# A change to a kernel

A Trainium2 kernel in raw Bass. Each change is traced through the code before it is run; then its result is given, and at the end why.

## The inputs

From the reference program:

~~~python
kernel_name = 'mk_gnn_ffn_d2_gnn_r8_9b8248'
~~~

The reference program's inputs, by name, type and shape:

~~~text
x: float32 [6250, 256]
src: int32 [100000]
dst: int32 [100000]
edge_attr_128: float32 [100000, 128]
L0_gnn_W: float32 [256, 8, 32]
L0_gnn_att_src: float32 [8, 32]
L0_gnn_att_dst: float32 [8, 32]
L0_gnn_bias: float32 [256]
L0_ffn_gamma: float32 [256]
L0_ffn_beta: float32 [256]
L0_ffn_Wr: float32 [256, 8]
L0_ffn_br: float32 [8]
L0_ffn_W1: float32 [8, 256, 512]
L0_ffn_b1: float32 [8, 512]
L0_ffn_W2: float32 [8, 512, 256]
L0_ffn_b2: float32 [8, 256]
L1_gnn_W_edge: float32 [128, 256]
L1_gnn_b_edge: float32 [256]
L1_gnn_W1: float32 [256, 256]
L1_gnn_b1: float32 [256]
L1_gnn_W2: float32 [256, 256]
L1_gnn_b2: float32 [256]
L1_gnn_eps: float32 []
L1_gnn_gamma: float32 [256]
L1_gnn_beta: float32 [256]
L1_ffn_router_w1: float32 [256, 128]
L1_ffn_router_b1: float32 [128]
L1_ffn_router_w2: float32 [128, 6]
L1_ffn_router_b2: float32 [6]
L1_ffn_expert_w1: float32 [6, 256, 256]
L1_ffn_expert_b1: float32 [6, 256]
L1_ffn_expert_w2: float32 [6, 256, 256]
L1_ffn_expert_b2: float32 [6, 256]
L1_ffn_expert_w3: float32 [6, 256, 256]
L1_ffn_expert_b3: float32 [6, 256]
~~~

## The kernel

This version passes the check below. Parts that the changes do not touch are left out, as marked.

~~~python
import concourse.bass as bass
from concourse import mybir
from contextlib import ExitStack
fp32 = mybir.dt.float32
bf16 = mybir.dt.bfloat16
i32 = mybir.dt.int32
u32 = mybir.dt.uint32
ALU = mybir.AluOpType
ACT = mybir.ActivationFunctionType
AX = mybir.AxisListType
P = 128
N = 6250
D = 256
KD = D // P
E = 100000
HEADS = 8
HD = D // HEADS
# ... lines 18 to 24 left out
CB = 8
# ... lines 26 to 34 left out
HC = CB // 2
# ... lines 36 to 38 left out
GN = GT * P
PARTS = 3
GN_BITS = GN.bit_length() - 1
RT = 7
# ... lines 43 to 45 left out
HW = HD + 1
MSG = HEADS * HW
SC = 2 * CB
# ... lines 49 to 59 left out
def gather_semaphore(nc, mem, name):
    return mem.top.enter_context(nc.semaphore(name))
# ... lines 62 to 67 left out
    mem.used = []
# ... lines 69 to 74 left out
    before = eng.snap(further + body)
# ... lines 76 to 78 left out
def phase_load(nc, mem, a):
    with ExitStack() as ctx:
        sem = lambda n: new_semaphore(nc, mem, ctx, n)
        zeroed, made, loaded = sem("ld_zeroed"), sem("ld_made"), sem("ld_loaded")
# ... lines 83 to 121 left out
def phase_edges(nc, mem, a):
    with ExitStack() as ctx:
        sb = lambda n, s, d=fp32: ctx.enter_context(nc.sbuf_tensor(n, s, d))
        sem = lambda n: new_semaphore(nc, mem, ctx, n)
# ... lines 126 to 162 left out
        def _(sp):
# ... lines 164 to 175 left out
            sp.dma_start(raw_next[0:rows, CQ - 1, :],
                         a["dst"][whole + 1:whole + 1 + rows * P].rearrange("(p e) -> p e", e=P)).then_inc(loaded, 16)
            sp.dma_start(raw_next[rows:rows + 1, CQ - 1, 0:E % P - 1],
                         a["dst"][whole + 1 + rows * P:E].unsqueeze(0)).then_inc(loaded, 16)
            sp.wait_ge(step, 6)
            sp.dma_start(mem.reset_flat[0:1].unsqueeze(0), first_reset[:, :]).then_inc(stored, 16)
# ... lines 182 to 190 left out
            sp.dma_start(flat[:, :, :], mem.range_flat[:, :].unsqueeze(0)).then_inc(back, 16)
# ... lines 192 to 198 left out
            sp.dma_start(mem.flags[:, :, :].rearrange("o k w -> o (k w)"),
                         mem.flags_flat[:, :].rearrange("k w -> (k w)").unsqueeze(0)).then_inc(flags_in, 16)
        @block.vector
        def _(dve):
# ... lines 203 to 212 left out
            nc.vector.tensor_scalar(real_min[:, :, :], dstf[:, :, :], 0.0, float(NT * P), ALU.is_lt, ALU.mult).then_inc(step, 1)
# ... lines 214 to 223 left out
            nc.vector.tensor_tensor(falls[:, :, :], falls[:, :, :], real_next[:, :, :], ALU.mult).then_inc(next_step, 1)
            nc.vector.tensor_scalar(reset[:, :, :], reset[:, :, :], -BIG, None, ALU.mult).then_inc(step, 1)
# ... lines 226 to 230 left out
            nc.vector.tensor_scalar(mem.general_steps[:, :], unsorted[:, :], float(NB), None, ALU.mult).then_inc(next_step, 1)
# ... lines 232 to 240 left out
            for src, dst in ((srcf, mem.src_idx), (dstf, mem.dst_e)):
                for q in range(CQ):
# ... lines 243 to 245 left out
                    nc.vector.tensor_copy(dst[:, q * P:q * P + w], ps[:, n_tr % 2, 0:w]).then_inc(ev, 1)
# ... lines 247 to 264 left out
            nc.vector.tensor_scalar(in_order[:, :], unsorted[:, :], -1.0, 1.0, ALU.mult, ALU.add).then_inc(ends_step, 1)
# ... lines 266 to 270 left out
            for h in range(2):
                at = slice(h * HEADS // 2, (h + 1) * HEADS // 2)
                nc.vector.tensor_copy(chain[:, 0, at, 1:SC], any_end[:, 0, 0:SC - 1].unsqueeze(1)
                                      .to_broadcast([NS, HEADS // 2, SC - 1])).then_inc(ends_step, 1)
                nc.vector.tensor_copy(chain[:, 1, at, 1:SC], any_end[:, 1, SC - 1:0:-1].unsqueeze(1)
                                      .to_broadcast([NS, HEADS // 2, SC - 1])).then_inc(ends_step, 1)
# ... lines 277 to 279 left out
            nc.vector.tensor_scalar(mem.flags[:, :, 2], mem.flags[:, :, 2], in_order[:, 0:1], None, ALU.mult).then_inc(ends_step, 1)
# ... lines 281 to 297 left out
def layernorm_stats(nc, mem, name, src, first=None):
    with ExitStack() as ctx:
        sb = lambda n, s: ctx.enter_context(nc.sbuf_tensor(f"{name}_{n}", s, fp32))
        sem = lambda n: new_semaphore(nc, mem, ctx, f"{name}_{n}")
# ... lines 302 to 309 left out
        def _(dve):
# ... lines 311 to 319 left out
            nc.vector.tensor_scalar(mem.mean[:, :], total[:, :], 0.5, None, ALU.mult).then_inc(step, 1)
            nc.vector.scalar_tensor_tensor(diff[:, :], diff[:, :], 0.25, diff[:, :],
                                           op0=ALU.mult, op1=ALU.mult).then_inc(step, 1)
            dve.wait_ge(step, NT + 5)
            nc.vector.scalar_tensor_tensor(var[:, :], m2[:, :], 1.0 / D, diff[:, :],
                                           op0=ALU.mult, op1=ALU.add).then_inc(step, 1)
# ... lines 326 to 334 left out
def phase_project(nc, mem, a):
    WN = MSG + HEADS
    with ExitStack() as ctx:
        sb = lambda n, s: ctx.enter_context(nc.sbuf_tensor(f"pj_{n}", s, fp32))
        sem = lambda n: new_semaphore(nc, mem, ctx, f"pj_{n}")
# ... lines 340 to 346 left out
        ps_t = ctx.enter_context(nc.psum_tensor("pj_pst", [P, KD, GN], fp32))
# ... lines 348 to 350 left out
        h_done, h_taken, a_taken, cleared = sem("h_done"), sem("h_taken"), sem("a_taken"), sem("cleared")
# ... lines 352 to 355 left out
        def _(pool):
            pool.memset(mem.acc[:, :, :], 0.0).then_inc(cleared, 1)
            pool.wait_ge(cleared, 1)
# ... lines 359 to 364 left out
        def _(sp):
            for k in range(KD):
                sp.dma_start(Wh(k)[:, :, 0:HD], a["L0_gnn_W"][k * P:(k + 1) * P, :, :]).then_inc(w_in, 16)
# ... lines 368 to 380 left out
        def _(dve):
            dve.wait_ge(w_in, 64)
            for k in range(KD):
                for w in range(2):
                    nc.vector.tensor_tensor(prod[:, k, w, :].rearrange("p (h d) -> p h d", d=HD), Wh(k)[:, :, 0:HD],
                                            att[:, w, :].rearrange("p (h d) -> p h d", d=HD), ALU.mult).then_inc(prods, 1)
# ... lines 387 to 391 left out
            def apply(g, s, i, nt):
                dve.wait_ge(tr_done, g + 1)
                for j in range(nt):
                    t = g * GT + j
                    nc.vector.tensor_scalar(xs[:, s, j, :], tile_at(mem.X, t), col(mem.mean, t), col(mem.rstd, t),
                                            ALU.subtract, ALU.mult).then_inc(xs_ready, 1)
# ... lines 398 to 426 left out
        def _(act):
            act.sem_inc(h_taken, 2)
            act.sem_inc(hs_free, 2)
            def group(g, s, i, nt):
# ... lines 431 to 434 left out
                for j in range(nt):
                    t = g * GT + j
                    act.wait_ge(h_done, t + 1)
                    nc.scalar.activation(hs[:, s, j, :], ps_h[:, j % 2, 0:WN], ACT.Copy).then_inc(h_taken, 1)
# ... lines 439 to 460 left out
def phase_node_scores(nc, mem):
    with ExitStack() as ctx:
        sb = lambda n, s, d=fp32: ctx.enter_context(nc.sbuf_tensor(f"ns_{n}", s, d))
        sem = lambda n: new_semaphore(nc, mem, ctx, f"ns_{n}")
        both = sb("both", [P, NT, 2 * HEADS])
# ... lines 466 to 491 left out
        def _(dve):
            nc.vector.memset(best_src[:, :, :], -BIG).then_inc(start, 1)
            dve.wait_ge(start, 1)
            def body(b):
                first, count, before = pairs_loop(dve, mem, b)
                for j in range(CB):
                    c = b * CB + j
                    nc.vector.tensor_copy(ends[:, 0, :], cols(mem.src_idx, c, 1).to_broadcast([P, P])).then_inc(ends_ready, 1)
                    nc.vector.tensor_copy(ends[:, 1, :], cols(mem.dst_e, c, 1).to_broadcast([P, P])).then_inc(ends_ready, 1)
# ... lines 501 to 515 left out
                    with dve.Fori(0, count) as r:
                        q, t = before * CB + count * j + r, tile_of(first, r)
# ... lines 518 to 521 left out
                        nc.vector.tensor_scalar(outside[:, :], inside[:, :], BIG, -BIG, ALU.mult, ALU.add).then_inc(step, 1)
                        dve.wait_ge(step, q * STEPS + 2)
                        nc.vector.tensor_tensor(cand[:, :, :], rows[:, :, :],
                                                outside[:, :].unsqueeze(1).to_broadcast([P, HEADS, P]), ALU.add).then_inc(step, 1)
# ... lines 526 to 535 left out
            nc.vector.scalar_tensor_tensor(limit, limit, NEG_SLOPE, limit, op0=ALU.mult, op1=ALU.max).then_inc(split, 1)
            dve.wait_ge(split, 3)
            left = both[:, :, :]
            for k in range(PARTS):
                part = mem.parts[:, :, k * 2 * HEADS:(k + 1) * 2 * HEADS]
                nc.vector.tensor_copy(part, left).then_inc(split, 1)
                dve.wait_ge(split, 2 * k + 4)
                if k < PARTS - 1:
                    nc.vector.tensor_tensor(rest[:, k, :, :], left, part, ALU.subtract).then_inc(split, 1)
# ... lines 545 to 547 left out
        def _(pe):
            def body(b):
                for j in range(CB):
                    c = b * CB + j
# ... lines 552 to 564 left out
def phase_attention(nc, mem, acc):
    LEAD = 3
    with ExitStack() as ctx:
        sb = lambda n, s, d=fp32: ctx.enter_context(nc.sbuf_tensor(f"at_{n}", s, d))
        sem = lambda n: new_semaphore(nc, mem, ctx, f"at_{n}")
        msg = mem.room[:, :].rearrange("p (s c f) -> p s c f", s=SLOTS, c=SC)
        member = [sb(f"member{k}", [P, CB, P]) for k in range(3)]
        member_t = sb("member_t", [P, RING_T * EB], bf16)
        dst_row = sb("dst_row", [P, 2, EB])
        zeros = sb("zeros", [P, CB * PT], bf16)
# ... lines 575 to 577 left out
        score, shift, above = sb("score", [P, HEADS, SC]), sb("shift", [P, HEADS, SC]), sb("above", [P, HEADS, SC])
        run_f, run_b, run_to, run_max = (sb(n, [P, P]) for n in ("run_f", "run_b", "run_to", "run_max"))
        carry_row, carry_col = sb("carry_row", [1, 2, HEADS, SC]), sb("carry_col", [P, 2])
        bound = sb("bound", [1, 2, HEADS])
        early, fall, scale, scale_1 = (sb(n, [1, HEADS]) for n in ("early", "fall", "scale", "scale_1"))
        ps_a = ctx.enter_context(nc.psum_tensor("at_ps", [P, 3, 512], fp32))
        ps_s = ctx.enter_context(nc.psum_tensor("at_pss", [P, 2, 512], fp32))
        ps_t = ctx.enter_context(nc.psum_tensor("at_pst", [P, 512], fp32))
        ps_c = ctx.enter_context(nc.psum_tensor("at_psc", [P, 512], fp32))
        ps_r = ctx.enter_context(nc.psum_tensor("at_psr", [P, 512], fp32))
        made, marked, spread, taken = sem("made"), sem("marked"), sem("spread"), sem("taken")
        scored, turned, scanned, crossed = sem("scored"), sem("turned"), sem("scanned"), sem("crossed")
        chained, carried, carry_in, turned_back = sem("chained"), sem("carried"), sem("carry_in"), sem("turned_back")
        shifted, weighted, msg_done = sem("shifted"), sem("weighted"), sem("msg_done")
        scale_in, scale_ready, scale_spread, rescaled = sem("scale_in"), sem("scale_ready"), sem("scale_spread"), sem("rescaled")
        first_ready, first_read, first_summed, first_out = \
            sem("first_ready"), sem("first_read"), sem("first_summed"), sem("first_out")
        more_ready, more_read, more_summed, more_out = sem("more_ready"), sem("more_read"), sem("more_summed"), sem("more_out")
        slot_read = sem("slot_read")
        landed = [gather_semaphore(nc, mem, "at_landed" + str(s)) for s in range(SLOTS)]
        reset_in = [sem(f"reset_in{s}") for s in range(2)]
        chain_in = [sem(f"chain_in{s}") for s in range(2)]
        dst_in = [sem(f"dst_in{s}") for s in range(2)]
# ... lines 601 to 606 stand in the diff
        def heads_first(tile, h0):
            return tile[:, :, h0:h0 + HEADS].rearrange("p c h -> p h c")
        def weight_col(s):
            return msg[:, s, :, :].rearrange("p c (h w) -> p h c w", w=HW)[:, :, :, HD]
# ... lines 611 to 619 left out
        def has(n, k):
            return not isinstance(k, int) or k + n < NS
# ... lines 622 to 626 left out
        def _(sp):
            for k in range(NS):
# ... lines 629 to 641 left out
                sp.dma_start(chain_reset[:, k % 2, :], mem.chain_flat[k, :].unsqueeze(0)).then_inc(chain_in[k % 2], 16)
# ... lines 643 to 653 left out
        @block.vector
        def _(dve):
            dve.sem_inc(spread, RING_T)
            dve.sem_inc(first_read, 2)
# ... lines 658 to 666 stand in the diff
            def mark_t(k, s, i):
                for p in range(2):
                    b = 2 * k + p
                    first, count, before = pairs_loop(dve, mem, b)
# ... lines 671 to 676 left out
            def take_spread(k, s):
                for p in range(2):
                    ins = nc.vector.tensor_reduce(of_dst[:, s % 2, p * CB:(p + 1) * CB, :],
                                                  ps_s[:, p, 0:CB * PT].rearrange("p (c k h) -> p c h k", c=CB, k=PARTS),
                                                  AX.X, ALU.add)
                ins.then_inc(taken, 1)
            def scores(k, s, i):
                dve.wait_ge(landed[s], 16 * SC * (i + 1))
                dve.wait_ge(taken, k + 1)
                if not isinstance(k, int) or k > 0:
# ... lines 687 to 690 left out
                nc.vector.scalar_tensor_tensor(score[:, :, :], score[:, :, :], NEG_SLOPE, score[:, :, :],
                                               op0=ALU.mult, op1=ALU.max).then_inc(scored, 1)
# ... lines 693 to 705 left out
            def flag(k, w):
                return mem.flags[0:1, k, w:w + 1] if isinstance(k, int) else \
                    mem.flags[0:1, bass.ds(k, 1), w:w + 1].rearrange("o k w -> o (k w)")
            def carry_over(k, s, i):
# ... lines 710 to 715 left out
                nc.vector.tensor_scalar(fall[:, :], fall[:, :], 0.0, flag(k, 2), ALU.min, ALU.mult).then_inc(chained, 1)
                nc.vector.scalar_tensor_tensor(bound[:, 0, :], carry_row[:, 0, :, SC - 1], flag(k, 0), edge_of[0],
                                               op0=ALU.add, op1=ALU.max).then_inc(chained, 1)
            def scan_edges(k, s, i):
                dve.wait_ge(carry_in, k + 1)
                nc.vector.tensor_tensor_scan(run_to[:, :], resets[:, s % 2, 0, :], turn, carry_col[:, 0:1],
                                             ALU.add, ALU.max).then_inc(scanned, 1)
                dve.wait_ge(scanned, 4 * k + 3)
                nc.vector.tensor_tensor_scan(run_max[:, ::-1], resets[:, s % 2, 1, ::-1], run_to[:, ::-1], carry_col[:, 1:2],
                                             ALU.add, ALU.max).then_inc(scanned, 1)
            def shift_scores(k, s, i):
                dve.wait_ge(turned_back, k + 1)
                nc.vector.tensor_tensor(above[:, :, :], turn_back.rearrange("p (h c) -> p h c", c=SC),
                                        heads_first(of_dst[:, s % 2, :, :], HEADS), ALU.max).then_inc(shifted, 1)
                dve.wait_ge(shifted, 2 * k + 1)
                nc.vector.tensor_tensor(shift[:, :, :], score[:, :, :], above[:, :, :], ALU.subtract).then_inc(shifted, 1)
            def scale_less_one(k):
                dve.wait_ge(scale_in, k + 1)
                nc.vector.tensor_scalar(scale_1[:, :], scale[:, :], 1.0, None, ALU.subtract).then_inc(scale_ready, 1)
            def mark_first(k, p):
                b = 2 * k + p
                pairs = body_pairs(dve, mem, b)
                dve.wait_ge(first_read, b + 1)
# ... lines 739 to 748 stand in the diff
                dve.wait_ge(first_out, 2 * k + 2)
                dve.wait_ge(more_out, further + 1)
                of_tile = tile_at(acc, first).rearrange("p (h w) -> p h w", w=HW)
                nc.vector.scalar_tensor_tensor(of_tile, ps_r[:, 0:HEADS].unsqueeze(2).to_broadcast([P, HEADS, HW]), 1.0, of_tile,
                                               op0=ALU.add, op1=ALU.mult).then_inc(rescaled, 1)
            def mark_further(k, p, pairs):
                first, count, _, further = pairs
                with dve.If(count > 1):
                    with dve.Fori(1, count) as r:
                        dve.wait_ge(more_read, further + r)
                        mark(member[2], 2 * k + p, tile_of(first, r)).then_inc(more_ready, 1)
# ... lines 760 to 772 left out
            def body(k, s, i):
# ... lines 774 to 776 left out
                pairs0 = mark_first(k, 0)
# ... lines 778 to 782 left out
                pairs1 = mark_first(k, 1)
                weigh(k, s, 1)
                if has(1, k):
                    scan_step(*nxt)
                    carry_over(*nxt)
                rescale(k, pairs0)
                weigh(k, s, 2)
                if has(1, k):
                    scan_edges(*nxt)
                weigh(k, s, 3)
                if has(1, k):
                    shift_scores(*nxt)
                    scale_less_one(k + 1)
                mark_further(k, 0, pairs0)
                mark_further(k, 1, pairs1)
                if has(LEAD, k):
                    mark_t(*later(LEAD, k, s, i))
# ... lines 800 to 806 stand in the diff
                    if p == 0:
                        pe.wait_ge(taken, k)
                    ins = nc.tensor.matmul(ps_s[:, p, 0:CB * PT], zeros[:, 0:P], zeros[:, :],
                                           start=True, stop=False, skip_group_check=True)
# ... lines 811 to 813 left out
                    with pe.Fori(0, count) as r:
                        q, t = before + r, tile_of(first, r)
                        pe.wait_ge(marked, q + 1)
                        for j in range(CB):
# ... lines 818 to 823 left out
            def cross_chunks(k):
                pe.wait_ge(scanned, 4 * k + 2)
                nc.tensor.matmul(ps_c[0:1, 0:VW], run_f[:, P - 1:P], mem.perm[:, 0, :], start=True, stop=False, skip_group_check=True)
                nc.tensor.matmul(ps_c[0:1, VW:2 * VW], run_b[:, 0:1], mem.perm[:, 1, :], start=True, stop=False, skip_group_check=True)
                heads = ps_c[0:1, 0:2 * VW].rearrange("p (w v) -> p w v", v=VW)[:, :, 0:P]\
# ... lines 829 to 831 left out
            def carry_columns(k):
                pe.wait_ge(chained, CHAINED * k + 2)
                for w in range(2):
                    ins = nc.tensor.matmul(ps_t[:, 2 * P + w:2 * P + w + 1], carry_row[:, w, :, :].rearrange("p h c -> p (h c)"),
                                           mem.ones[0:1, 0:1], start=True, stop=True)
                ins.then_inc(carried, 1)
            def turn_max(k):
                pe.wait_ge(scanned, 4 * k + 4)
                nc.tensor.transpose(turn_back, run_max[:, :], mem.ident[:, :]).then_inc(turned_back, 1)
            def spread_scale(k):
                pe.wait_ge(scale_ready, k + 1)
                pe.wait_ge(first_ready, 2 * k + 1)
                nc.tensor.matmul(ps_r[:, 0:HEADS], member[0][0:1, 0, :], scale_1[:, :], start=True, stop=True).then_inc(scale_spread, 1)
            def products(which, k, s, p, half):
                for j in range(half * HC, (half + 1) * HC):
                    c = p * CB + j
                    ins = nc.tensor.matmul(ps_a[:, which, 0:MSG], member[which][:, j, :], msg[:, s, c, :], start=(j == 0), stop=False)
                return ins
            def first_half(k, s, p, half):
# ... lines 851 to 856 stand in the diff
                    ins.then_inc(first_read, 1)
            def add_so_far(which, t):
                return nc.tensor.matmul(ps_a[:, which, 0:MSG], mem.ident[:, :], tile_at(acc, t), start=False, stop=True)
            def further_tiles(k, s, p, pairs):
# ... lines 861 to 876 left out
            def body(k, s, i):
                if has(1, k):
                    turn_scores(k + 1)
                pairs0 = body_pairs(pe, mem, 2 * k)
                pairs1 = body_pairs(pe, mem, 2 * k + 1)
# ... lines 882 to 889 left out
                add_so_far(0, pairs0[0]).then_inc(first_summed, 1)
# ... lines 891 to 895 left out
                add_so_far(1, pairs1[0]).then_inc(first_summed, 1)
                further_tiles(k, s, 0, pairs0)
                further_tiles(k, s, 1, pairs1)
                if has(LEAD, k):
                    spread_scores(*later(LEAD, k, s, i), slot_read)
# ... lines 901 to 906 stand in the diff
                act.wait_ge(carried, k + 1)
                nc.scalar.activation(carry_col[:, :], ps_t[:, 2 * P:2 * P + 2], ACT.Copy).then_inc(carry_in, 1)
            def scale_of(k):
                act.wait_ge(chained, CHAINED * k + 5)
# ... lines 911 to 916 stand in the diff
                nc.scalar.activation(tile_at(acc, t), ps_a[:, p, 0:MSG], ACT.Copy).then_inc(first_out, 1)
            def copy_further(k, pairs):
                first, count, _, further = pairs
                with act.If(count > 1):
                    with act.Fori(1, count) as r:
                        act.wait_ge(more_summed, further + r)
                        nc.scalar.activation(tile_at(acc, tile_of(first, r)), ps_a[:, 2, 0:MSG], ACT.Copy).then_inc(more_out, 1)
# ... lines 924 to 926 left out
            def body(k, s, i):
                pairs0 = body_pairs(act, mem, 2 * k)
                pairs1 = body_pairs(act, mem, 2 * k + 1)
# ... lines 930 to 932 left out
                copy_first(k, 0, pairs0[0])
                if has(1, k):
                    weights(k + 1, (s + 1) % SLOTS)
                copy_first(k, 1, pairs1[0])
                copy_further(k, pairs0)
                copy_further(k, pairs1)
            steps(act, body)
def phase_attention_out(nc, mem, a, acc):
    TC = 7
    with ExitStack() as ctx:
        sb = lambda n, s: ctx.enter_context(nc.sbuf_tensor(f"ao_{n}", s, fp32))
        sem = lambda n: new_semaphore(nc, mem, ctx, f"ao_{n}")
# ... lines 945 to 950 left out
        heads = acc[:, :, :].rearrange("p t (h w) -> p t h w", w=HW)
# ... lines 952 to 963 left out
        def _(dve):
            nc.vector.memset(mem.X[:, FULL_T, :], 0.0).then_inc(tail_zero, 1)
            nc.vector.tensor_scalar(den[:, :, :], heads[:, :, :, HD], 1e-16, None, ALU.add).then_inc(step, 1)
# ... lines 967 to 970 left out
            def scale(n):
                t = n * TC
                nc.vector.tensor_tensor(msg[:, n % 2, :, :].rearrange("p t (h d) -> p t h d", d=HD),
                                        heads[:, t:t + TC, :, 0:HD],
                                        den[:, t:t + TC, :].unsqueeze(3).to_broadcast([P, TC, HEADS, HD]),
                                        ALU.mult).then_inc(scaled, 1)
            scale(0)
            for n in range(NT // TC):
                t = n * TC
                part = msg[:, n % 2, :, :]
                dve.wait_ge(scaled, n + 1)
                nc.vector.tensor_tensor(part, part, bias[:, :].unsqueeze(1).to_broadcast([P, TC, D]), ALU.add).then_inc(biased, 1)
# ... lines 983 to 993 left out
def phase_normalize(nc, mem, name, src, dst, bias_ap=None, table=None):
    UN = 7
    with ExitStack() as ctx:
        sb = lambda n, s: ctx.enter_context(nc.sbuf_tensor(f"{name}_{n}", s, fp32))
        sem = lambda n: new_semaphore(nc, mem, ctx, f"{name}_{n}")
# ... lines 999 to 1003 left out
        if table is not None:
            @block.sync
            def _(sp):
                sp.dma_start(bias[:, :], bias_ap.partition_broadcast(P)).then_inc(bias_in, 16)
                for t in range(0, NT, UN):
                    sp.wait_ge(done, NT + t + UN)
                    sp.dma_start(table[t * P:(t + UN) * P, :].rearrange("(t p) f -> p t f", p=P),
                                 dst[:, t:t + UN, 0:D]).then_inc(stored, 16)
                sp.wait_ge(stored, 16 * (NT // UN))
        @block.vector
        def _(dve):
            with dve.Fori(0, NT // UN) as i:
                for j in range(UN):
                    t = i * UN + j
                    nc.vector.tensor_scalar(tile_at(dst, t, D), tile_at(src, t), col(mem.mean, t), col(mem.rstd, t),
                                            ALU.subtract, ALU.mult).then_inc(done, 1)
            dve.wait_ge(done, NT)
            if table is not None:
                dve.wait_ge(bias_in, 16)
                with dve.Fori(0, NT // UN) as i:
                    for j in range(UN):
                        t = i * UN + j
                        nc.vector.tensor_tensor(tile_at(dst, t, D), tile_at(dst, t, D), bias[:, :], ALU.add).then_inc(done, 1)
# ... lines 1027 to 1029 left out
def phase_route(nc, mem, a, m, src):
    NE, BUFS = m.experts, 3
    with ExitStack() as ctx:
        sb = lambda n, s, d=fp32: ctx.enter_context(nc.sbuf_tensor(f"{m.name}r_{n}", s, d))
        pb = lambda n, s: ctx.enter_context(nc.psum_tensor(f"{m.name}r_{n}", s, fp32))
        sem = lambda n: new_semaphore(nc, mem, ctx, f"{m.name}r_{n}")
# ... lines 1036 to 1041 left out
        part = lambda n: sb(n, [P, RT, NE])
# ... lines 1043 to 1048 left out
        before = sb("before", [P, P])
# ... lines 1050 to 1054 left out
        ps_t = pb("pst", [P, 2, KD, GN])
        ps_rh = pb("psrh", [P, GN])
        ps_l = pb("psl", [P, 2, 512])
        ps_c = pb("psc", [P, 512])
        w_in, made, xs_ready, tr_done, xt_ready = sem("w_in"), sem("made"), sem("xs_ready"), sem("tr_done"), sem("xt_ready")
# ... lines 1060 to 1068 left out
        def _(sp):
            sp.dma_start(br[:, :], a[m.router_bias].unsqueeze(0)).then_inc(w_in, 16)
            if m.router_hidden:
                sp.dma_start(wr1[:, :, :], a["L1_ffn_router_w1"].rearrange("(k p) h -> p k h", p=P)).then_inc(w_in, 16)
                sp.dma_start(br1[:, :], a["L1_ffn_router_b1"].unsqueeze(1), allow_slow_non_contiguous=True).then_inc(w_in, 16)
# ... lines 1074 to 1087 left out
        def _(pool):
            pool.iota(number[:, :, :], pattern=[[0, RT], [1, NE]], base=-NE, channel_multiplier=0,
                      allow_small_or_imprecise_dtypes=True).then_inc(made, 1)
            pool.iota(region[:, :, :], pattern=[[0, RT], [REGION, NE]], base=0, channel_multiplier=0,
                      allow_small_or_imprecise_dtypes=True).then_inc(made, 1)
            pool.memset(before[:, :], 1.0).then_inc(made, 1)
            pool.memset(keep[:, :, :], 1.0).then_inc(made, 1)
            pool.wait_ge(made, 4)
            pool.affine_select(out=before[:, :], in_=before[:, :], compare_op=ALU.is_ge, fill=0.0,
                               base=-1, pattern=[[1, P]], channel_multiplier=-1).then_inc(made, 1)
            pool.memset(keep[:, :, 0], 0.0).then_inc(made, 1)
            pool.memset(chosen[:, :, :], 0.0).then_inc(made, 1)
            pool.memset(pad[:, :, :], 0.0).then_inc(made, 1)
            pool.iota(pad_id[:, :], pattern=[[2, GT]], base=2 * NT * P, channel_multiplier=2 * GT,
                      allow_small_or_imprecise_dtypes=True).then_inc(made, 1)
            pool.wait_ge(made, 9)
            pool.tensor_copy(pad[:, :, D], pad_id[:, :]).then_inc(made, 1)
# ... lines 1105 to 1115 left out
        def _(dve):
# ... lines 1117 to 1123 left out
            def apply(n):
# ... lines 1125 to 1127 left out
                for j in range(RT):
                    t = n * RT + j
                    v.tensor_scalar(xs[:, s, j, 0:D], tile_at(src, t, D), col(mem.mean, t), col(mem.rstd, t),
                                    ALU.subtract, ALU.mult).then_inc(xs_ready, 1)
            def choose(n):
# ... lines 1133 to 1155 left out
                v.tensor_tensor_scan(so_far[:, :, :].rearrange("p e t -> p (e t)"), keep[:, :, :].rearrange("p e t -> p (e t)"),
                                     chosen[:, :, :].rearrange("p e t -> p (e t)"), 0.0, ALU.mult, ALU.add).then_inc(sel_ready, 1)
# ... lines 1158 to 1168 left out
            dve.wait_ge(made, 10)
# ... lines 1170 to 1192 left out
        def _(pe):
# ... lines 1194 to 1228 left out
            for n, h, u, t0, nt in halves:
# ... lines 1230 to 1232 left out
                if h == 0 and n >= 1:
                    if n == 1:
                        pe.wait_ge(made, 10)
# ... lines 1236 to 1238 left out
        def _(act):
            act.wait_ge(w_in, 16 * m.router_loads)
            for n, h, u, t0, nt in halves:
                act.wait_ge(tr_done, u + 1)
                feature_major(nc, m, xT[:, u % 2, :, :], ps_t[:, u % 2, :, :], nt * P).then_inc(xt_ready, 1)
                if m.router_hidden:
                    act.wait_ge(rh_done, u + 1)
                    nc.scalar.activation(rh[:, u % 2, 0:nt * P], ps_rh[:, 0:nt * P], ACT.Relu, bias=br1[:, 0:1]).then_inc(rh_ready, 1)
                    if h == 0 and n >= 1:
                        act.wait_ge(raised, n)
                        nc.scalar.activation(L[:, :, :], L[:, :, :], ACT.Exp).then_inc(softened, 1)
            if m.router_hidden:
                act.wait_ge(raised, NR)
                nc.scalar.activation(L[:, :, :], L[:, :, :], ACT.Exp).then_inc(softened, 1)
            act.wait_ge(exp_in, 1)
            nc.scalar.activation(ex[:, :], diff[:, :], ACT.Exp).then_inc(exp_done, 1)
# ... lines 1255 to 1261 left out
def phase_experts(nc, mem, a, m):
    NE, LAYERS = m.experts, len(m.weights)
# ... lines 1264 to 1266 left out
    with ExitStack() as ctx:
        sb = lambda n, s, d=fp32: ctx.enter_context(nc.sbuf_tensor(f"{m.name}e_{n}", s, d))
        pb = lambda n, s: ctx.enter_context(nc.psum_tensor(f"{m.name}e_{n}", s, fp32))
        sem = lambda n: new_semaphore(nc, mem, ctx, f"{m.name}e_{n}")
# ... lines 1271 to 1280 left out
        ps_t = pb("pst", [P, KD, GN])
# ... lines 1282 to 1378 left out
        def _(act):
# ... lines 1380 to 1387 left out
            for l in range(hiddens):
                nc.scalar.activation(B[l][:, :, :].rearrange("p e b -> p (e b)"), ps_t[:, 0, l * NE * HB:(l + 1) * NE * HB],
                                     ACT.Copy).then_inc(b_ready, 1)
            act.wait_ge(b_ready, hiddens)
            def turned(g):
                act.wait_ge(tr_done, g + 1)
                feature_major(nc, m, xT, ps_t, GN).then_inc(xt_ready, 1)
                act.wait_ge(dest_ready, g if isinstance(g, int) and g > 0 else (g if not isinstance(g, int) else 1))
# ... lines 1396 to 1408 left out
def phase_combine(nc, mem, m, out=None):
    TC = 7
    STEPS = NT // TC
    with ExitStack() as ctx:
        sb = lambda n, s, d=fp32: ctx.enter_context(nc.sbuf_tensor(f"{m.name}c_{n}", s, d))
        sem = lambda n: new_semaphore(nc, mem, ctx, f"{m.name}c_{n}")
# ... lines 1415 to 1419 left out
        def _(dve):
            for n in range(STEPS):
                s = n % 2
                dve.wait_ge(rows_in[s], 16 * (n // 2 + 1))
                for w in range(2):
                    for j in range(TC):
                        t = n * TC + j
                        ins = nc.vector.scalar_tensor_tensor(tile_at(mem.X, t), rows[:, s, j, w, :], m.w12[:, t, w:w + 1],
                                                             tile_at(mem.X, t), op0=ALU.mult, op1=ALU.add)
# ... lines 1429 to 1453 left out
def sparse_moe(nc, mem, a, m, src, out=None):
# ... lines 1455 to 1464 left out
def phase_edge_messages(nc, mem, a, acc):
    RING = 4
    with ExitStack() as ctx:
        sb = lambda n, s, d=fp32: ctx.enter_context(nc.sbuf_tensor(f"em_{n}", s, d))
        pb = lambda n, s: ctx.enter_context(nc.psum_tensor(f"em_{n}", s, fp32))
        sem = lambda n: new_semaphore(nc, mem, ctx, f"em_{n}")
        We = sb("We", [P, D])
        msg = sb("msg", [P, RING, CB, D])
        attr = sb("attr", [P, 2, CB, ED])
        attr_t = sb("attr_t", [P, 2, EB])
        member = [sb(f"member{k}", [P, CB, P]) for k in range(3)]
# ... lines 1476 to 1481 stand in the diff
        first_ready, more_ready = sem("first_ready"), sem("more_ready")
        summed, acc_done, slot_read = sem("summed"), sem("acc_done"), sem("slot_read")
        landed = [gather_semaphore(nc, mem, "em_landed" + str(s)) for s in range(RING)]
        attr_in = [sem(f"attr_in{s}") for s in range(2)]
# ... lines 1486 to 1496 left out
        def _(sp):
            sp.dma_start(We[:, :], a["L1_gnn_W_edge"]).then_inc(w_in, 16)
            def load(b, s, i):
                sp.wait_ge(tr_done, 2 * b + 2)
                if isinstance(b, int) and b == NB - 1:
# ... lines 1502 to 1507 left out
                else:
                    rows = a["edge_attr_128"][b * EB:(b + 1) * EB, :] if isinstance(b, int) else \
# ... lines 1510 to 1513 left out
        def _(pool):
            for b in range(NB):
# ... lines 1516 to 1518 left out
                for j in range(CB):
                    c = b * CB + j
                    pool.indirect_dma_start(msg[:, s, j, :], None, mem.xn_table[:, :],
                                            bass.IndirectOffsetOnAxis(ap=mem.src_idx[:, c:c + 1].bitcast(u32), axis=0))\
                        .then_inc(landed[s], 16)
        @block.vector
# ... lines 1525 to 1533 stand in the diff
            def mark_first(b, s):
                first, _, _ = pairs_loop(dve, mem, b)
                mark(member[s % 2], b, first).then_inc(first_ready, 1)
            def add(b, s, i):
                dve.wait_ge(landed[s], 16 * CB * (i + 1))
                for h in range(2):
                    half = slice(h * HC, (h + 1) * HC)
                    dve.wait_ge(e_done, 2 * b + (h + 5))
                    nc.vector.tensor_tensor(msg[:, s, half, :], ps_e[h][:, :, :], msg[:, s, half, :], ALU.add)\
                        .then_inc(add_done, 1)
            def accumulate(q, t, bank):
                dve.wait_ge(acc_done, q + 1)
                dve.wait_ge(summed, q + 2)
                nc.vector.tensor_tensor(tile_at(acc, t, D), ps_a[:, bass.ds(bank, 1), 0:D].rearrange("p a f -> p (a f)"),
                                        tile_at(acc, t, D), ALU.add).then_inc(acc_done, 1)
            first, _, _ = pairs_loop(dve, mem, 0)
            mark(member[0], 0, first).then_inc(first_ready, 1)
            add(0, 0, 0)
            def body(b, s, i):
                first, count, before, further = body_pairs(dve, mem, b)
                with dve.If(count > 1):
                    with dve.Fori(1, count) as r:
                        dve.wait_ge(summed, before + r + is_further(r))
                        mark(member[2], b, tile_of(first, r)).then_inc(more_ready, 1)
# ... lines 1558 to 1564 left out
        def _(pe):
# ... lines 1566 to 1569 left out
            def turn(b, s, i, free=None):
                pe.wait_ge(attr_in[s % 2], 16 * (i + 1))
                for h in range(2):
                    pe.wait_ge(at_ready, 2 * b + (h + 1))
                    for j in range(HC):
                        ins = nc.tensor.transpose(ps_t[:, h, j * P:(j + 1) * P], attr[:, s % 2, h * HC + j, :], mem.ident[:, :])
# ... lines 1576 to 1578 left out
            def edge_linear(b, s):
                for h in range(2):
                    pe.wait_ge(at_ready, 2 * b + (h + 3))
                    pe.wait_ge(add_done, 2 * b + (h - 1))
                    for j in range(HC):
                        c = h * HC + j
                        ins = nc.tensor.matmul(ps_e[h][:, j, :], attr_t[:, s % 2, c * P:(c + 1) * P], We[:, :], start=True, stop=True)
                    ins.then_inc(e_done, 1)
            def products(bank, marks, s, b):
                for j in range(CB):
                    if bank == 0 and j % HC == 0:
                        pe.wait_ge(relu_done, 2 * b + (j // HC + 1))
                    ins = nc.tensor.matmul(ps_a[:, bank, 0:D], marks[:, j, :], msg[:, s, j, :], start=(j == 0), stop=(j == CB - 1))
# ... lines 1592 to 1594 left out
            for h in range(2):
                pe.wait_ge(at_ready, h + 3)
                for j in range(HC):
                    c = h * HC + j
                    ins = nc.tensor.matmul(ps_e[h][:, j, :], attr_t[:, 0, c * P:(c + 1) * P], We[:, :], start=True, stop=True)
                ins.then_inc(e_done, 1)
            def body(b, s, i):
# ... lines 1602 to 1608 left out
                products(0, member[s % 2], s, b).then_inc(summed, 1)
                with pe.If(count > 1):
                    with pe.Fori(1, count) as r:
                        pe.wait_ge(more_ready, further + r)
                        pe.wait_ge(acc_done, before + r + is_further(r))
                        products(1, member[2], s, b).then_inc(summed, 1)
# ... lines 1615 to 1620 stand in the diff
                    act.wait_ge(tr_done, 2 * b + (h + 5))
                    act.wait_ge(e_done, 2 * b + (h + 1))
                    nc.scalar.activation(attr_t[:, s % 2, h * HC * P:(h + 1) * HC * P], ps_t[:, h, :], ACT.Copy)\
                        .then_inc(at_ready, 1)
            take_attr(0, 0)
            take_attr(1, 1)
            def body(b, s, i):
                for h in range(2):
                    half = slice(h * HC, (h + 1) * HC)
                    act.wait_ge(add_done, 2 * b + (h + 1))
                    nc.scalar.activation(msg[:, s, half, :], msg[:, s, half, :], ACT.Relu).then_inc(relu_done, 1)
# ... lines 1632 to 1634 left out
def phase_node_mlp(nc, mem, a, acc):
    LN_ = (N - NG * GN)
    with ExitStack() as ctx:
        sb = lambda n, s, d=fp32: ctx.enter_context(nc.sbuf_tensor(f"ml_{n}", s, d))
        pb = lambda n, s: ctx.enter_context(nc.psum_tensor(f"ml_{n}", s, fp32))
        sem = lambda n: new_semaphore(nc, mem, ctx, f"ml_{n}")
# ... lines 1641 to 1650 left out
        scale, shift, std = sb("scale", [P, KD]), sb("shift", [P, KD]), sb("std", [P, KD])
        yT = sb("yT", [P, 2, KD, GN])
        ps_t = pb("pst", [P, KD, GN])
# ... lines 1654 to 1669 left out
        def _(dve):
# ... lines 1671 to 1674 left out
            def group(g, nt):
                dve.wait_ge(tr_done, g + 1)
                for j in range(nt):
                    t = g * GT + j
                    s = j % 2
                    nc.vector.tensor_scalar(xn[:, s, :], tile_at(mem.X, t), col(mem.mean, t), col(mem.rstd, t),
                                            ALU.subtract, ALU.mult).then_inc(xn_done, 1)
                    dve.wait_ge(xn_done, t + 1)
                    nc.vector.scalar_tensor_tensor(hs[:, j, :], xn[:, s, :], eps1[:, 0:1], tile_at(acc, t, D),
                                                   op0=ALU.mult, op1=ALU.add).then_inc(hs_ready, 1)
# ... lines 1685 to 1698 left out
            nc.vector.tensor_scalar(shift[:, :], mv[:, :, 1], EPS, None, ALU.add).then_inc(step, 1)
# ... lines 1700 to 1702 left out
            nc.vector.tensor_tensor(scale[:, :], scale[:, :], vecs[:, 2, :], ALU.mult).then_inc(step, 1)
            dve.wait_ge(step, 6)
            nc.vector.tensor_tensor(shift[:, :], mv[:, :, 0], scale[:, :], ALU.mult).then_inc(step, 1)
            dve.wait_ge(step, 7)
            nc.vector.tensor_tensor(shift[:, :], vecs[:, 3, :], shift[:, :], ALU.subtract).then_inc(scaled, 1)
# ... lines 1708 to 1746 left out
        def _(act):
            act.wait_ge(w_in, 16 * 7)
            def group(g, nt):
                w = nt * P
                act.wait_ge(tr_done, g + 2)
                nc.scalar.activation(hT[:, :, 0:w], ps_t[:, :, 0:w], ACT.Copy).then_inc(ht_ready, 1)
# ... lines 1753 to 1765 left out
            nc.scalar.activation(std[:, :], shift[:, :], ACT.Sqrt).then_inc(rooted, 1)
# ... lines 1767 to 1775 left out
def build(nc, a, out):
    mem = Mem()
    mem.NBP = CQ * BQ
    top = ExitStack()
    with top:
        sb = lambda n, s, d=fp32: top.enter_context(nc.sbuf_tensor(n, s, d))
        mem.x_sorted = nc.dram_tensor("x_sorted", [8 * REGION, XW], fp32, kind="Internal").ap()
        mem.y_table = nc.dram_tensor("y_table", [2 * NT * P + 2 * GN, D], fp32, kind="Internal").ap()
        mem.tick = top.enter_context(nc.semaphore("tick"))
        mem.rooted = top.enter_context(nc.semaphore("rooted"))
        mem.roots = 0
        mem.used, mem.top = [], top
        dr = lambda n, s, d=fp32: nc.dram_tensor(n, s, d, kind="Internal").ap()
        mem.dst_flat, mem.reset_flat = dr("dst_flat", [NCH * P]), dr("reset_flat", [NCH * P + 1])
        mem.chain_flat, mem.flags_flat = dr("chain_flat", [NS, 2 * P]), dr("flags_flat", [NS, 3])
        mem.range_flat = dr("range_flat", [2, mem.NBP], i32)
        mem.h_table, mem.xn_table = dr("h_table", [NT * P, MSG]), dr("xn_table", [NT * P, D])
        mem.ident = sb("ident", [P, P])
        mem.perm = sb("perm", [P, 2, VW])
        mem.flags = sb("flags", [1, NS, 3])
        mem.iota_row = sb("iota_row", [P, P])
        mem.node_id = sb("node_id", [P, NT])
        mem.neg_base = sb("neg_base", [P, NT])
        mem.ones = sb("ones", [P, P])
        mem.zeros = sb("zeros", [P, P])
        mem.src_idx = sb("src_idx", [P, NCH], i32)
        mem.dst_e = sb("dst_e", [P, NCH])
        mem.general_steps = sb("general_steps", [1, 1], i32)
        mem.ranges = sb("ranges", [1, mem.NBP], i32)
        mem.mean, mem.rstd = sb("mean", [P, NT]), sb("rstd", [P, NT])
        mem.room = sb("room", [P, SLOTS * SC * MSG])
        mem.X = mem.room[:, 0:NT * D].rearrange("p (t f) -> p t f", f=D)
        mem.spare = mem.room[:, NT * D:]
        acc = mem.acc = sb("acc", [P, NT, MSG])
        with ExitStack() as inner:
            mem.parts = inner.enter_context(nc.sbuf_tensor("parts", [P, NT, PT], bf16))
# ... lines 1812 to 1866 left out
~~~

## The check

Each version is built for the chip and then run in the instruction-level simulator with its race detector on. The run must end, and the outputs must be finite and agree with the reference within bounds. A version can fail by a data race, a semaphore race, a deadlock, NaN or inf, wrong values, a read of memory that it has not written, or a refusal by the build. The simulator fills memory that was never written with NaN and refuses most reads of bytes that still belong to an earlier tile.

## Change 1, to the kernel above

~~~diff
--- before.py
+++ after.py
@@ -601,6 +601,8 @@
         CHAINED = 6
         turn = ps_t[:, 0:P]
         turn_back = ps_t[:, P:2 * P]
+        weight = ps_t[:, 3 * P:4 * P].rearrange("p (c h) -> p c h", h=HEADS)
+        iota_row = ps_r[:, P:2 * P]
         cross = [ps_c[0:1, w * VW:w * VW + P] for w in range(2)]
         edge_of = [ps_c[0:1, w * VW + P:(w + 1) * VW] for w in range(2)]
         block = ctx.enter_context(nc.Block())
@@ -658,9 +660,9 @@
             dve.sem_inc(more_read, 1)
             nc.vector.memset(zeros[:, :], 0.0).then_inc(made, 1)
             nc.vector.memset(bound[:, :, :], -BIG).then_inc(made, 1)
-            dve.wait_ge(made, 2)
+            dve.wait_ge(made, 3)
             def mark(dst, b, t):
-                return nc.vector.scalar_tensor_tensor(dst[:, :, :], mem.iota_row[:, :].unsqueeze(1).to_broadcast([P, CB, P]),
+                return nc.vector.scalar_tensor_tensor(dst[:, :, :], iota_row.unsqueeze(1).to_broadcast([P, CB, P]),
                                                       col(mem.neg_base, t),
                                                       cols(mem.dst_e, b * CB, CB).unsqueeze(2).to_broadcast([P, CB, P]),
                                                       op0=ALU.subtract, op1=ALU.is_equal)
@@ -739,10 +741,11 @@
                 mark(member[p], b, pairs[0]).then_inc(first_ready, 1)
                 return pairs
             def weigh(k, s, quarter):
-                dve.wait_ge(weighted, k + 1)
+                dve.wait_ge(weighted, 2 * k + 1)
                 part = msg[:, s, quarter * HC:(quarter + 1) * HC, :].rearrange("p c (h w) -> p (c h) w", w=HW)
+                by = weight[:, quarter * HC:(quarter + 1) * HC, :].rearrange("p c h -> p (c h)")
                 nc.vector.tensor_tensor(part[:, :, 0:HD], part[:, :, 0:HD],
-                                        part[:, :, HD:HW].to_broadcast([P, HC * HEADS, HD]), ALU.mult).then_inc(msg_done, 1)
+                                        by.unsqueeze(2).to_broadcast([P, HC * HEADS, HD]), ALU.mult).then_inc(msg_done, 1)
             def rescale(k, pairs):
                 first, _, _, further = pairs
                 dve.wait_ge(scale_spread, k + 1)
@@ -800,7 +803,7 @@
             steps(dve, body)
         @block.tensor
         def _(pe):
-            pe.wait_ge(made, 2)
+            pe.wait_ge(made, 3)
             def spread_scores(k, s, i, free=None):
                 for p in range(2):
                     b = 2 * k + p
@@ -851,6 +854,8 @@
                 if half == 0:
                     pe.wait_ge(first_ready, 2 * k + p + 1)
                     pe.wait_ge(first_out, 2 * k + p + 1)
+                if p == 0 and half == 0:
+                    pe.wait_ge(weighted, 2 * k + 2)
                 pe.wait_ge(msg_done, 4 * k + 2 * p + half + 1)
                 ins = products(p, k, s, p, half)
                 if half == 1:
@@ -901,6 +906,7 @@
             steps(pe, body)
         @block.scalar
         def _(act):
+            nc.scalar.activation(iota_row, mem.iota_row[:, :], ACT.Copy).then_inc(made, 1)
             act.sem_inc(first_out, 2)
             act.sem_inc(more_out, 1)
             def take_carry(k):
@@ -911,6 +917,7 @@
                 nc.scalar.activation(scale[:, :], fall[:, :], ACT.Exp).then_inc(scale_in, 1)
             def weights(k, s):
                 act.wait_ge(shifted, 2 * k + 2)
+                nc.scalar.activation(weight.rearrange("p c h -> p h c"), shift[:, :, :], ACT.Exp).then_inc(weighted, 1)
                 nc.scalar.activation(weight_col(s), shift[:, :, :], ACT.Exp).then_inc(weighted, 1)
             def copy_first(k, p, t):
                 act.wait_ge(first_summed, 2 * k + p + 1)
@@ -1476,6 +1483,7 @@
         ps_t = pb("pst", [P, 2, HC * P])
         ps_e = [pb(f"pse{s}", [P, HC, D]) for s in range(2)]
         ps_a = pb("psa", [P, 2, 512])
+        iota_row = ps_a[:, 0, D:D + P]
         cleared, w_in, part_in = sem("cleared"), sem("w_in"), sem("part_in")
         tr_done, at_ready, e_done = sem("tr_done"), sem("at_ready"), sem("e_done")
         add_done, relu_done = sem("add_done"), sem("relu_done")
@@ -1525,9 +1533,9 @@
         def _(dve):
             dve.sem_inc(acc_done, 1)
             nc.vector.memset(acc[:, :, 0:D], 0.0).then_inc(cleared, 1)
-            dve.wait_ge(cleared, 1)
+            dve.wait_ge(cleared, 2)
             def mark(dst, b, t):
-                return nc.vector.scalar_tensor_tensor(dst[:, :, :], mem.iota_row[:, :].unsqueeze(1).to_broadcast([P, CB, P]),
+                return nc.vector.scalar_tensor_tensor(dst[:, :, :], iota_row.unsqueeze(1).to_broadcast([P, CB, P]),
                                                       col(mem.neg_base, t),
                                                       cols(mem.dst_e, b * CB, CB).unsqueeze(2).to_broadcast([P, CB, P]),
                                                       op0=ALU.subtract, op1=ALU.is_equal)
@@ -1615,6 +1623,7 @@
             batches(pe, body)
         @block.scalar
         def _(act):
+            nc.scalar.activation(iota_row, mem.iota_row[:, :], ACT.Copy).then_inc(cleared, 1)
             act.sem_inc(at_ready, 2)
             def take_attr(b, s):
                 for h in range(2):
~~~

### Trace

1. The diff, hunk by hunk.
- 601: names `weight` (columns 384:512 of `ps_t`) and `iota_row` (columns 128:256 of `ps_r`) in `phase_attention`.
- 658: VectorE waits `made` 3; `mark` reads `iota_row` from PSUM.
- 739: `weigh` waits `weighted` 2k+1 and multiplies by `weight` instead of the weight column of `msg`.
- 800: TensorE waits `made` 3.
- 851: `first_half` gains `pe.wait_ge(weighted, 2 * k + 2)` for p=0, half=0.
- 901: ScalarE copies `mem.iota_row` into `ps_r` and increments `made`.
- 911: `weights` gains an `Exp` into `weight`; `weighted` now rises by 2 per step.
- 1476: names `iota_row` (columns 256:384 of bank 0 of `ps_a`) in `phase_edge_messages`.
- 1525: VectorE waits `cleared` 2; `mark` reads the PSUM copy.
- 1615: ScalarE copies `mem.iota_row` into `ps_a` and increments `cleared`.

2. Shapes and legality. `ps_t` is `[P, 512]` fp32, one 2 KiB bank. It holds `turn` 0:128, `turn_back` 128:256, the carry columns 256:258 and now `weight` 384:512. SC × HEADS = 16 × 8 = 128 columns, which fits. Quarter q takes c = 4q..4q+3, so 32 values, matching `HC * HEADS` = 32. `mark` and `weigh` each have one PSUM tensor input. The Trainium skill, PSUM — Partial Sum Buffer, allows VectorE one PSUM tensor input and allows ScalarE 4-byte writes into PSUM. No PSUM tensor is added, so the bank count stays at 3+2+1+1+1 = 8. The operands are legal.

3. `made` and `cleared`. `made` gets two VectorE memsets and one ScalarE copy, a total of 3. Both printed waits ask for 3, which only all three increments reach. A further waiter on `made` at 2 would now be ambiguous, but no printed line has one. `cleared` gets the memset of `acc` and the copy, total 2, and `dve.wait_ge(cleared, 2)` needs both. So each `iota_row` is written before the first `mark` reads it. The copy reads `mem.iota_row`; the lines that write it are left out.

4. `weighted`. Both increments come from ScalarE in `weights(k)`: values 1, 2 for k=0, then 3, 4 for k=1, and 2k+1, 2k+2 in general. `weigh(k)` needs only the PSUM copy and waits 2k+1. TensorE reads the weight column of `msg` in `products` and waits 2k+2 once per step, before its first product. Can `weigh` at 2k+1 clash with the second `Exp`? `weigh` writes columns 0:32 of each head and the second `Exp` writes column 32, so the SBUF bytes are disjoint. The counts agree on every trip.

5. Overwrite of `weight`. There is a single buffer. `weights(k + 1)` waits `shifted` 2(k+1)+2 = 2k+4, raised by the second instruction of `shift_scores(k+1)`. In the VectorE body that follows `weigh(k, s, 3)`. For k=0: `weigh(0, s, 3)`, then `shift_scores(1)` raises `shifted` to 4, then ScalarE overwrites `weight`. The same page gives VectorE's queue as strict FIFO, so the reads of step k sit ahead of that increment. The bytes of `weight` are covered.

6. The bank of `ps_t`. That page also states that two different engines on one bank and quadrant at once collide, even at disjoint columns and even read against read. The question: is every new `weigh` read of this bank ordered against other engines' accesses? Body k=0 on VectorE, with CHAINED = 6:
- `carry_over(1)` raises `chained`; `rescale(0)`; then `weigh(0, s, 2)`, whose only wait is `weighted` 1, already met.
- TensorE `carry_columns(1)` waits `chained` 6+2 = 8 and writes `ps_t[:, 256:258]` on all 128 partitions. ScalarE `take_carry(1)` waits `carried` 2 and reads those columns.
- VectorE waits for that chain only in `scan_edges(1)`, `dve.wait_ge(carry_in, k + 1)`, which comes after `weigh(0, s, 2)`.
So `weigh(0, s, 2)` does not wait on the matmul or on the ScalarE read. The matmul's printed wait is on `chained`, raised before that `weigh` is issued. Likewise `turn_max(1)` waits `scanned` 8, raised in `scan_edges(1)`, and writes `turn_back`; the next VectorE instruction is `weigh(0, s, 3)`, and `turned_back` is awaited only afterwards in `shift_scores(1)`. Does TensorE's program order close these? That needs a `msg_done` wait of 3 or 4 ahead of `carry_columns` and `turn_max`; the call positions are in lines 882 to 895, left out. The printed waits of both functions do not provide it. Previously `weigh` touched SBUF only. The same pattern holds for a middle k; only the last step, where `has(1, k)` is false, lacks it.

7. The bank of `ps_r`. `spread_scale(k)` waits `scale_ready` k+1 and `first_ready` 2k+1, then writes `ps_r[:, 0:8]` on all partitions. For k=0, `first_ready` reaches 1 after `mark_first(0, 0)`. VectorE later runs `mark_first(0, 1)`, which waits `first_read` 2, met by the initial `sem_inc`, and now reads `ps_r[:, 128:256]`. `scale_spread` is awaited only in `rescale`, after `mark_first(k, 1)`. The matmul waits for 2k+1, not 2k+2, so neither access waits on the other. This is a TensorE write against a VectorE read in one bank. The `start=True` clears written-bits and leaves the `iota_row` data intact.

8. Bank 0 of `ps_a` in `phase_edge_messages`. D = 256, so `iota_row` is columns 256:384 of the 512-column bank 0, and `products(0, ...)` writes columns 0:256 of it. Take b=0 with count > 1: `dve.wait_ge(summed, before + r + is_further(r))` precedes the `mark` into `member[2]`; the definition of `is_further` is left out. `mark_first(b, s)` has no wait of its own and writes the alternate `member[s % 2]`, so it can run while TensorE forms the products of the other batch. Its call site is in lines 1558 to 1564, left out. No printed line keeps it apart from the bank-0 matmuls.

9. Deadlock and values. Every raised wait (3, 3, 2, 2k+1, 2k+2) has matching increments, and ScalarE's two copies carry no wait. TensorE's new wait asks for `weights(k)`, which `msg_done` 4k+1 already implied through `weigh`. No cycle is added. The values copied are the same fp32 numbers, so the arithmetic is unchanged.

10. Weighing. Shapes, counts, first writes and values close. What stays open is bank sharing: `weigh` against `carry_columns`, `take_carry` and `turn_max` in `ps_t` (step 6), `mark_first(k, 1)` against `spread_scale` in `ps_r` (step 7), and `mark` against `products` in the later phase (step 8). The first two arise in step k=0 of `phase_attention` and do not depend on the data. The forecast is that the race detector reports a PSUM bank conflict there; the remaining doubt is the left-out TensorE call order.

Verdict before the run: it fails with a data race (chance of passing: 17 in 100).

### Result

The version failed with a data race.

~~~text
PsumBankConflict: PSUM bank conflict (core 0): PE WRITE(at_pst) and the earlier Activation WRITE(at_pst) both use PSUM bank 5, partitions 0-31, and nothing orders them: the earlier instruction is Activation instruction #67 and engine PE is only synchronized with Activation instructions through #66.
Prior Instruction I-11090 : ACT Activation wait:S[at_shifted]>=2 out=[dt.float32@at_pst_set+384:[[512, 128], [1, 8], [8, 16]]] in=[dt.float32@at_shift_set:[[128, 128], [1, 128]], 0, 1, 0] func=ActivationFunctionType.Exp  update:S[at_weighted]++1
Current Instruction I-8478 :  PE Matmult wait:S[at_scored]>=R[PE_tmp_8475] out=[dt.float32@at_pst_set:[[512, 128], [1, 128]]] in=[dt.float32@ident_set:[[128, 128], [1, 128]], dt.float32@at_score_set:[[128, 128], [1, 128]]] start_tensor_calc=True stop_tensor_calc=True is_transpose=True tile_size=(128, 128) tile_position=(0, 0)  update:S[at_turned]++1
~~~

## Trying a fix

The prior access waits `at_shifted` >= 2: it is the first `Exp` of `weights(0)`, Activation #67, writing `at_pst` + 384. The current one is TensorE's `is_transpose` into `turn`, waiting only for `at_scored`; it knows ScalarE through #66. Both use bank 5, partitions 0-31. The change put `weight` there, where step 6 weighed other pairs. `ps_t` is busy with the next step throughout. Bank 2 of `ps_a` has free columns beyond MSG = 264; its products follow `more_ready`, hence `weigh(k, s, 3)`. There `weights(k + 1)` must follow `copy_further(k)`. The same slip: `spread_scale` must follow both first marks in `ps_r`; the later phase's `iota_row` fits bank 1, whose marks wait `summed`, if `mark_first` waits for all earlier products.

~~~diff
--- before.py
+++ after.py
@@ -602,5 +602,5 @@
         turn = ps_t[:, 0:P]
         turn_back = ps_t[:, P:2 * P]
-        weight = ps_t[:, 3 * P:4 * P].rearrange("p (c h) -> p c h", h=HEADS)
+        weight = ps_a[:, 2, 3 * P:4 * P].rearrange("p (c h) -> p c h", h=HEADS)
         iota_row = ps_r[:, P:2 * P]
         cross = [ps_c[0:1, w * VW:w * VW + P] for w in range(2)]
@@ -844,5 +844,5 @@
             def spread_scale(k):
                 pe.wait_ge(scale_ready, k + 1)
-                pe.wait_ge(first_ready, 2 * k + 1)
+                pe.wait_ge(first_ready, 2 * k + 2)
                 nc.tensor.matmul(ps_r[:, 0:HEADS], member[0][0:1, 0, :], scale_1[:, :], start=True, stop=True).then_inc(scale_spread, 1)
             def products(which, k, s, p, half):
@@ -939,9 +939,9 @@
                     scale_of(k + 1)
                 copy_first(k, 0, pairs0[0])
-                if has(1, k):
-                    weights(k + 1, (s + 1) % SLOTS)
                 copy_first(k, 1, pairs1[0])
                 copy_further(k, pairs0)
                 copy_further(k, pairs1)
+                if has(1, k):
+                    weights(k + 1, (s + 1) % SLOTS)
             steps(act, body)
 def phase_attention_out(nc, mem, a, acc):
@@ -1484,5 +1484,5 @@
         ps_e = [pb(f"pse{s}", [P, HC, D]) for s in range(2)]
         ps_a = pb("psa", [P, 2, 512])
-        iota_row = ps_a[:, 0, D:D + P]
+        iota_row = ps_a[:, 1, D:D + P]
         cleared, w_in, part_in = sem("cleared"), sem("w_in"), sem("part_in")
         tr_done, at_ready, e_done = sem("tr_done"), sem("at_ready"), sem("e_done")
@@ -1541,5 +1541,6 @@
                                                       op0=ALU.subtract, op1=ALU.is_equal)
             def mark_first(b, s):
-                first, _, _ = pairs_loop(dve, mem, b)
+                first, _, before = pairs_loop(dve, mem, b)
+                dve.wait_ge(summed, before + 1)
                 mark(member[s % 2], b, first).then_inc(first_ready, 1)
             def add(b, s, i):
~~~

Each bank that VectorE newly reads now changes hands through a semaphore: bank 2 by `more_ready`, `more_summed`, `more_out`, `shifted` and `weighted`; `ps_r` by `first_ready` and `scale_spread`; the later bank 1 by `more_ready`, `summed` and `acc_done`. No space is added. The risks are the left-out call order, the unprinted start value of `summed`, likely 1, and a left-out use of bank 2. The three moved waits appear to need only earlier work, so a deadlock is unlikely. Chance of passing: 72 in 100.

The patched version passed the check.

The run confirms that no conflict stops the check; it tested no hunk alone, and the patched version was not run on a chip. The patch cures the fault: `weight` and both `iota_row` copies stay in PSUM, at the price of a later `weights(k + 1)`, a later `spread_scale` and a `mark_first` that waits for all earlier products. "The three moved waits" is false: one wait is raised, one added and one call moved. That bank 2's products follow `more_ready` rested on left-out lines of `further_tiles`.

## Why change 1 failed

The rule comes from the Trainium skill, PSUM — Partial Sum Buffer: two engines in one bank and quadrant must be ordered, even at disjoint columns. Before the change, `weights` wrote only `weight_col(s)` in SBUF, so nothing had to order it against `turn_scores`. A chip would be harmed whenever the two overlap: that page reports `PSUM_COLLISION` and a mostly dropped ScalarE write.

The trace in hindsight. Right bank and rule, but a different pair: step 6 tested VectorE's `weigh` reads of `ps_t` and never tested the new ScalarE write against `turn_scores`. The list in step 10 of what stays open lacks that pair, and its forecast of where the conflict would be reported was wrong.

Step 9 is false in "which `msg_done` 4k+1 already implied through `weigh`": `weigh` waits `weighted` 2k+1, which implies only the first `Exp`, while TensorE asks for 2k+2.

Steps 6 and 8 rested on left-out call sites. The failing run stopped before it could report the pairs of steps 6 to 8. The patched version moves or orders all of them, so its pass does not show which would have been reported.

To carry over. When a buffer moves into spare columns of a PSUM bank already in use, check its writer as well as its readers against every other engine's access to that bank in the same quadrants, including the instruction that opens the next loop step ahead of the new wait.
